# A change to a kernel

A Trainium2 kernel in raw Bass. Each change is traced through the code before it is run; then its result is given, and at the end why.

## The inputs

From the reference program:

~~~python
kernel_name = 'mk_sandwich_d1_jaxref_r2_9a5a61'
~~~

The reference program's inputs, by name, type and shape:

~~~text
L0_attn_x: float32 [2, 4096, 512]
L0_attn_w_qkv: float32 [1536, 512]
L0_attn_w_proj: float32 [512, 512]
L0_attn_b_proj: float32 [512]
L0_ffn_Wq: float32 [512, 512]
L0_ffn_Wk: float32 [512, 512]
L0_ffn_Wv: float32 [512, 512]
L0_ffn_Wqa: float32 [512, 64]
L0_ffn_Wqb: float32 [64, 512]
L0_ffn_Wka: float32 [512, 64]
L0_ffn_Wkb: float32 [64, 512]
L0_ffn_Wg1a: float32 [512, 16]
L0_ffn_Wg1b: float32 [16, 512]
L0_ffn_bg1: float32 [512]
L0_ffn_Wg2a: float32 [512, 16]
L0_ffn_Wg2b: float32 [16, 512]
L0_ffn_bg2: float32 [512]
L0_ffn_We: float32 [512, 4]
L0_ffn_Wga: float32 [512, 64]
L0_ffn_Wgb: float32 [64, 512]
L0_ffn_norm_w: float32 [64]
L0_ffn_Wo: float32 [512, 512]
~~~

## The kernel

This version passes the check below. Parts that the changes do not touch are left out, as marked.

~~~python
import concourse.bass as bass
from concourse import mybir
from contextlib import ExitStack
BATCH, SEQ, C = 2, 4096, 512
P = 128
KT = C // P
TILES = SEQ // P
GT = 4
GROUPS = TILES // GT
ALL = BATCH * TILES
ALL_GROUPS = BATCH * GROUPS
H1, D1 = 16, 32
H2, D2 = 8, 64
PAIRS = H2 // 2
NEXP = 4
# ... lines 16 to 24 left out
W_SCALE = 64.0
QZ_SCALE = 64.0
TINY = 1e-30
LS_SCALE = 16.0
# ... lines 29 to 40 left out
L_COLS = 2 * P + NEXP
def sandwich_kernel(nc, x_d, wqkv_d, wproj_d, bproj_d, wb_d, wl_d, ws_d, wo_d, nw_d, consts_d, out_d):
# ... lines 43 to 52 left out
    with ExitStack() as ctx:
        def sb(name, *shape, dt=f32):
            return ctx.enter_context(nc.sbuf_tensor(name, [P, *shape], dt))
# ... lines 56 to 58 left out
        wl = sb("wl", 2, KT, L_COLS, dt=f16)
# ... lines 60 to 65 left out
        ident16 = sb("ident16", P, dt=f16)
# ... lines 67 to 71 left out
        mix = [sb("mix0", 2, KT, C, dt=f16), sb("mix1", 2, KT, C, dt=f16)]
        bias16 = sb("bias16", C, dt=f16)
        rk, ksum_q = sb("rk", BATCH, KT), sb("ksum_q", BATCH, KT)
        kden = sb("kden", BATCH, KT, P)
# ... lines 76 to 91 left out
        xn8 = cut(2 * GT, 2 * C, dt=f16)
        xT4 = cut(2, 2, KT, GT * P, dt=f16)
# ... lines 94 to 103 left out
        xnT, qz16 = cut(2, KT, P, dt=f16), cut(2, KT, P, dt=f16)
# ... lines 105 to 115 left out
        sil, x1 = cut(2, C, own=1), cut(2, C, own=1)
# ... lines 117 to 119 left out
        xr = cut(2, C, own=1)
        loaded_at = max(cursor[1], KT * 3 * C + KT * L_COLS + 5 * C)
        cursor[1] = loaded_at
        xb, qb, ob = cut(2, C, own=1), cut(2, KT, P, own=1), cut(2, C, own=1)
# ... lines 124 to 140 left out
        exs = sb("exs", 2, PAIRS, PATHS, 2)
        og, og16, ogT = sb("og", C), sb("og16", 2, C, dt=f16), sb("ogT", 2, KT, P, dt=f16)
        junk = sb("junk", C)
        same_c, same_d = sb("same_c", P), sb("same_d", P, dt=f16)
        ones16 = sb("ones16", P, dt=f16)
        centred16, halves16 = sb("centred16", P, dt=f16), sb("halves16", 2, dt=f16)
# ... lines 147 to 153 stand in the diff
        st1, mv1 = sb("st1", 6), sb("mv1", 2)
        ones = sb("ones", 1)
        lmax, ldiff, lexp, lsum, rr, rq = sb("lmax", 1), sb("ldiff", 4), sb("lexp", 4), sb("lsum", 1), sb("rr", 1), sb("rq", 1)
        lscore, lab, m4, hm = sb("lscore", 4), sb("lab", 1), sb("m4", 2, 4), sb("hm", NEXP, 2, dt=f16)
        kmax, ksum, krec, kfac = sb("kmax", H2), sb("ksum", H2), sb("krec", H2), sb("kfac", H2)
        oms, oln, ors = sb("oms", H2), sb("oln", H2), sb("ors", H2)
        psum = ctx.enter_context(nc.psum_tensor("psum", [P, 8, 512], f32))
        bank = [psum[:, i, :] for i in range(8)]
        bank16 = [x.bitcast(f16) for x in bank]
        sems = {}
        def S(name):
            if name not in sems:
# ... lines 166 to 179 stand in the diff
        }
        for names in CREDITS.values():
            for name in names:
                S(name)
        def cur(n):
            return n + 2
        def prev(n):
            return n + 1
        def loads(n, p):
            return (n - p) * 8 + 16
        def wait_alone(eng, sem, value):
            eng.wait_ge(sem, value)
            eng.nop(nofuse=True)
# ... lines 193 to 196 left out
        def _(sp):
            def load_tile(u, slot):
                sp.dma_start(x4[:, slot, :], x_t[bass.ds(u, 1), :, :].rearrange("a p c -> (a p) c")).then_inc(S(f"x4{slot}_in"), 16)
            def load(j, p):
                sp.dma_start(xb[:, p, :], x_p[bass.ds(j, 1), p, :, :].rearrange("a p c -> (a p) c")).then_inc(S(f"xb{p}_in"), 16)
                sp.dma_start(qb[:, p, :, :].rearrange("p a b -> p (a b)"),
                             q_p[bass.ds(j, 1), p, :, :].rearrange("a p c -> (a p) c")).then_inc(S(f"qb{p}_in"), 16)
            def turn_xn(n):
                wait_alone(sp, S("q1_pe"), prev(n))
                wait_alone(sp, S("xn_ok"), cur(n))
                sp.dma_start_transpose(xnT.rearrange("p x a b -> p (x a) b"), xn.rearrange("p x c -> p (x c)")).then_inc(S("xnT_in"), 16)
            def turn_og(n):
                wait_alone(sp, S("wo_pe"), prev(n))
                wait_alone(sp, S("og_ok"), cur(n))
                sp.dma_start_transpose(ogT[:, :, :, :].rearrange("p x a b -> p (x a) b"),
                                       og16[:, :, :].rearrange("p x c -> p (x c)")).then_inc(S("ogT_in"), 16)
            def store(j, p):
                wait_alone(sp, S("out_ok"), cur(j * 2 + p))
                sp.dma_start(out_p[bass.ds(j, 1), p, :, :].rearrange("a p c -> (a p) c"), ob[:, p, :]).then_inc(S(f"out{p}"), 16)
            sp.dma_start(cst[:, :], consts_d).then_inc(S("consts_in"), 16)
            for k in range(KT):
# ... lines 218 to 257 stand in the diff
        @block.tensor
        def _(pe):
            mm = nc.tensor.matmul
            for name in CREDITS["tensor"]:
                pe.sem_inc(S(name), 1)
            pe.wait_ge(S("setup"), 1)
            def mm3(out, lhs, rhs, start, stop):
# ... lines 265 to 299 stand in the diff
                pe.wait_ge(S("labi_ok"), cur(n))
                pe.wait_ge(S("am2_ok"), prev(n))
                mm(bank[6][:, 0:P], ones16[:, :], lab_i[:, :], start=True, stop=True).then_inc(S("rx_pe"), 1)
# ... lines 303 to 307 left out
            def gates(n):
                pe.wait_ge(S("low_ok"), cur(n))
                pe.wait_ge(S("am1_ok"), prev(n))
# ... lines 311 to 332 left out
            def project_q2(n):
                pe.wait_ge(S("ls_ok"), cur(n))
                second(bank[4], 2, 3).then_inc(S("q2_pe"), 1)
            def project_q1(n):
                pe.wait_ge(S("ls_ok"), cur(n))
                wide(n, 5, 0, "q1_pe")
            def cumulate(n, back):
# ... lines 340 to 350 left out
            def half_sums(n):
# ... lines 352 to 367 left out
            def scores(n, path):
# ... lines 369 to 375 left out
                last.then_inc(S("a_pe"), 1)
            def state_products(n, p, ahead):
                pe.wait_ge(S("vm_ok"), cur(n))
                pe.wait_ge(S("exs_ok"), cur(n))
                for pr in range(PAIRS):
                    for odd in range(2):
                        h = 2 * pr + odd
# ... lines 383 to 391 stand in the diff
                                  k2g[:, h * D2:(h + 1) * D2], vm[:, :, h * D2:(h + 1) * D2], start=True, stop=True)
                last.then_inc(S("u_pe"), 1)
            by_row = bank[7].rearrange("p (f o r d) -> p f o r d", f=2, o=2, r=2)
            def inter_sparse(n, front):
                pe.wait_ge(S("state_ok"), cur(n))
                pe.wait_ge(S("q2T_ok"), cur(n))
                pe.wait_ge(S("am1_ok"), cur(n))
                pe.wait_ge(S("carry_ok"), cur(n))
# ... lines 400 to 428 left out
            def out_mm(n, back):
                pe.wait_ge(S("ogT_in"), n * 16 + 17)
                if back:
                    pe.wait_ge(S("osum_ok"), cur(n + 1))
                else:
                    pe.wait_ge(S("out_ok"), prev(n))
# ... lines 435 to 450 stand in the diff
                    intra(m, mp)
                if front:
# ... lines 453 to 488 stand in the diff
                               k == 0, k == KT - 1)
# ... lines 490 to 496 stand in the diff
                               k == 0, k == KT - 1)
                last.then_inc(S("q_pe"), 1)
            def moments(g, p, t, first, final):
                pe.wait_ge(S("kl_ok"), cur(g * GT + t))
                if first and g > 0:
                    pe.wait_ge(S("moment_ok"), 2)
                for j in range(KT):
                    for x, y_, begins, ends in ((0, 0, True, False), (0, 1, False, False), (1, 0, False, True)):
# ... lines 505 to 515 stand in the diff
                if b == 0:
                    pe.wait_ge(S("kacc_ok"), cur(ALL - 1))
                for g in range(KT):
                    for x in range(2):
                        last = mm(bank[0][:, b * KT + g:b * KT + g + 1], kacc[b][:, x, g * P:(g + 1) * P], ones[:, :],
# ... lines 521 to 530 left out
            def mixing(b):
# ... lines 532 to 534 left out
                    pe.wait_ge(S("moment_ok"), 2 * BATCH)
                else:
# ... lines 537 to 544 stand in the diff
                group(g + 1, 0)
            group(GROUPS - 1, 1, final=True)
            group(GROUPS, 0, first=True)
# ... lines 548 to 577 stand in the diff
        def _(act):
            ac = nc.scalar.activation
# ... lines 580 to 583 left out
            for k in range(KT):
                act.wait_ge(S(f"wqk{k}_in"), 16)
                ac(wqk[:, 0, k, :], w_in[:, k, :], ACT.Copy, scale=W_SCALE).then_inc(S("wqk_high"), 1)
            act.wait_ge(S("setup"), 1)
            def rstd_of(n, k, src, eps):
                ac(junk[:, :], src, ACT.Square, accum_out=ss[:, k, :]).then_inc(S(f"ss{k}_ok"), 1)
                act.wait_ge(S(f"ss{k}_ok"), n + 1)
                ac(lnv[:, k, :], ss[:, k, :], ACT.Ln, bias=eps[:, :], scale=1.0 / C).then_inc(S(f"lnv{k}_ok"), 1)
                act.wait_ge(S(f"lnv{k}_ok"), n + 1)
                ac(rstd[:, k, :], lnv[:, k, :], ACT.Exp, scale=-0.5).then_inc(S(f"rstd{k}"), 1)
# ... lines 594 to 609 stand in the diff
                act.wait_ge(S("rstd1"), n + 1)
                act.wait_ge(S("xnT_in"), n * 16 + 1)
                ac(xn[:, 0], x1[:, p, :], ACT.Copy, scale=rstd[:, 1, :]).then_inc(S("xnh_ok"), 1)
# ... lines 613 to 624 stand in the diff
                up, down = slice(0, LORA), slice(LORA, P)
                parts = bank[7][:, 0:2 * P].rearrange("p (x c) -> p x c", x=2)
                ac(low[up, 0:4:2, :], parts[up], ACT.Copy, scale=LOW_SCALE)
                ac(low[down, 1, :], parts[down, 0, :], ACT.Identity, bias=one_rows[down, :], scale=LOW_SCALE)
                ac(low[down, 3, :], parts[down, 1, :], ACT.Copy, scale=LOW_SCALE).then_inc(S("low1_ok"), 1)
            def front_label(n):
                act.wait_ge(S("lab_ok"), n + 1)
                act.wait_ge(S("rx_pe"), prev(n))
                ac(lab_i[:, :], ident16[:, :], ACT.Copy, scale=lab[:, :]).then_inc(S("labi_ok"), 1)
            def front_router(n):
                act.wait_ge(S("ldiff_ok"), cur(n))
                ac(lexp[:, :], ldiff[:, :], ACT.Exp, scale=1.0 / W_SCALE, accum_out=lsum[:, :]).then_inc(S("lexp_ok"), 1)
# ... lines 637 to 646 left out
            def front_sig_high(n):
                act.wait_ge(S("ls_ok"), cur(n))
                ac(ls16[:, 0].rearrange("p a b -> p (a b)"), logsig[:, 0:2, :].rearrange("p a b -> p (a b)"), ACT.Copy,
                   scale=LS_SCALE).then_inc(S("lsh_ok"), 1)
            def front_sig(n):
                ac(logsig[:, 2, :], logsig[:, 2, :], ACT.Exp).then_inc(S("sig_ok"), 1)
# ... lines 653 to 655 left out
            def front_ke(n):
                act.wait_ge(S("kd_ok"), cur(n))
                ac(kd, kd, ACT.Exp).then_inc(S("ke_ok"), 1)
# ... lines 659 to 667 left out
            def front_exs(n, p):
                act.wait_ge(S("sum_pe"), cur(n))
                act.wait_ge(S("state_ok"), prev(n))
                ac(exs[:, p, :, :, :].rearrange("p a b c -> p (a b c)"), bank[1][:, 0:PAIRS * 10], ACT.Exp,
                   scale=1.0 / LS_SCALE).then_inc(S("exs_ok"), 1)
# ... lines 673 to 680 left out
            def back_square(n):
                act.wait_ge(S("osum_ok"), cur(n))
                act.wait_ge(S("oms_ok"), prev(n))
                ac(osq, osum, ACT.Square).then_inc(S("osq_ok"), 1)
            def back_rms(n):
                act.wait_ge(S("oms_ok"), n + 2)
                ac(oln[:, :], oms[:, :], ACT.Ln, bias=zero_eps[:, :], scale=1.0 / D2).then_inc(S("oln_ok"), 1)
                act.wait_ge(S("oln_ok"), n + 1)
                act.wait_ge(S("on_ok"), prev(n))
                ac(ors[:, :], oln[:, :], ACT.Exp, scale=-0.5).then_inc(S("ors_ok"), 1)
            def back_og_high(n):
                act.wait_ge(S("ogf_ok"), cur(n))
                act.wait_ge(S("ogT_in"), n * 16 + 1)
                ac(og16[:, 0, :], og[:, :], ACT.Copy).then_inc(S("ogh_ok"), 1)
# ... lines 695 to 736 stand in the diff
                act.wait_ge(S("xmv_ok"), u + 1)
# ... lines 738 to 747 stand in the diff
                act.wait_ge(S("kacc_ok"), prev(u))
                ac(k16[:, 0, :], bank[2], ACT.Relu).then_inc(S("kh_ok"), 1)
            def query(g, m):
                if m == 0:
                    act.wait_ge(S("q4_out"), g * (16 * GT) + 1)
                act.wait_ge(S("q_pe"), g * KT + m + 2)
                ac(q4[:, :, m, :], bank[3].rearrange("p (t c) -> p t c", t=GT), ACT.Relu,
                   scale=1.0 / W_SCALE).then_inc(S("q_read"), 1)
            def high(u, slot, moments_before=None):
                act.wait_ge(S("xf_ok"), cur(u))
                if moments_before is not None:
                    act.wait_ge(S("moment_pe"), prev(moments_before))
                ac(xn8[:, slot, 0:C], xf, ACT.Copy).then_inc(S("xh_ok"), 1)
            def store_q(g):
                wait_alone(act, S("q_read"), g * KT + KT + 1)
# ... lines 763 to 765 left out
            def group(g, p, ahead=True, more=True):
                for t in range(GT):
                    next_p, next_t = (1 - p, t + 1) if t < GT - 1 else (p, 0)
                    go = more if t == GT - 1 else ahead
                    now = g * GT + t
# ... lines 771 to 778 stand in the diff
                store_q(g)
            def keep_moments(b):
                act.wait_ge(S("moment_pe"), cur(b * TILES + TILES - 1))
# ... lines 782 to 785 left out
            def mixed(b):
                act.wait_ge(S("ctx_ok"), (6, 8)[b])
                for g in range(KT):
                    act.wait_ge(S("mix_pe"), b * KT + g + 1)
                    ac(mix_f[:, b, g, :], bank[MIX_BANKS[b][g]], ACT.Copy, scale=rk[:, b, g:g + 1]).then_inc(S("mix_f_ok"), 1)
# ... lines 791 to 798 stand in the diff
            keep_moments(0)
            with act.Fori(GROUPS, ALL_GROUPS - 2, 2) as g:
                group(g, 0)
                group(g + 1, 1)
            group(ALL_GROUPS - 2, 0, more=False)
            group(ALL_GROUPS - 1, 1, ahead=False, more=False)
            keep_moments(1)
# ... lines 806 to 821 stand in the diff
                wait_alone(act, S("out_ok"), cur(ALL - 2 + p))
                act.dma_start(out_p[bass.ds(ALL // 2 - 1, 1), p, :, :].rearrange("a p c -> (a p) c"),
# ... lines 824 to 975 left out
        def _(dve):
# ... lines 977 to 990 left out
            for k in range(KT):
                dve.wait_ge(S(f"wqk{k}_in"), 16)
# ... lines 993 to 1001 left out
            def split(n, dst, src, high, done):
# ... lines 1003 to 1014 stand in the diff
            def back_masks(n):
                dve.wait_ge(S("a_pe"), n * 2 + 2)
                dve.wait_ge(S("o_pe"), prev(n))
                for odd in range(2):
                    last = ve.tensor_tensor(am1[:, odd, :, :], bank[(2, 5)[odd]].rearrange("p (a b) -> p a b", a=PAIRS),
                                            causal.unsqueeze(1).to_broadcast([P, PAIRS, P]), ALU.mult)
                last.then_inc(S("am1_ok"), 1)
            def back_masks2(n):
                dve.wait_ge(S("a_pe"), n * 2 + 3)
                dve.wait_ge(S("am_ok"), prev(n))
                for odd in range(2):
                    last = ve.tensor_tensor(am2[:, odd, :, :], bank[(4, 6)[odd]].rearrange("p (a b) -> p a b", a=PAIRS),
                                            same_c[:, :].unsqueeze(1).to_broadcast([P, PAIRS, P]), ALU.mult)
                last.then_inc(S("am2_ok"), 1)
# ... lines 1029 to 1039 left out
            def back_carry(n, reset):
                if reset:
                    ve.memset(carryx, 0.0).then_inc(S("carry_ok"), 1)
                    return
                for half in range(2):
                    last = ve.tensor_tensor(carryx[:, 2 * half:2 * half + 2, :], bank[3 * half].rearrange("p (r c) -> p r c", r=2),
                                            statex[:, 2 * half:2 * half + 2, :], ALU.add)
                last.then_inc(S("carry_ok"), 1)
# ... lines 1048 to 1053 left out
                ve.tensor_scalar(to, of[:, :, 0, :], m4[:, p, 0:1], None, ALU.mult).then_inc(S("sel_ok"), 1)
                for e in range(1, NEXP):
                    dve.wait_ge(S("sel_ok"), n * 4 + e)
                    ve.scalar_tensor_tensor(to, of[:, :, e, :], m4[:, p, e:e + 1], to, ALU.mult, ALU.add).then_inc(S("sel_ok"), 1)
            def back_join(n):
                dve.wait_ge(S("o_pe"), cur(n))
                dve.wait_ge(S("sel_ok"), n * 4 + 4)
                ve.tensor_tensor(osum, bank[7], osum, ALU.add).then_inc(S("osum_ok"), 1)
            def front_low(n):
                dve.wait_ge(S("low1_ok"), cur(n))
# ... lines 1064 to 1066 left out
                minus = (ALU.mult, ALU.subtract)
                ve.scalar_tensor_tensor(low[down, 0:4:2, :], parts[up], LOW_SCALE, low[up, 0:4:2, :], *minus)
                ve.scalar_tensor_tensor(low[g_low, 1, :], parts[g, 0, :], LOW_SCALE, low[g, 1, :], *minus)
                ve.tensor_scalar(low[g_copy, 1, :], parts[g, 0, :], LOW_SCALE, None, ALU.mult)
# ... lines 1071 to 1077 stand in the diff
                ve.tensor_scalar(ldiff[:, :], logits, lmax[:, :], None, ALU.subtract).then_inc(S("ldiff_ok"), 1)
            def front_label(n):
                dve.wait_ge(S("lscore_ok"), n + 1)
                ve.reduce_max(lab[:, :], lscore[:, :], X).then_inc(S("lab_ok"), 1)
            def front_onehot(n, p):
                dve.wait_ge(S("lab_ok"), n + 1)
                dve.wait_ge(S("vm_ok"), prev(n))
                ve.tensor_scalar(m4[:, p, :], score, lab[:, :], None, ALU.is_equal).then_inc(S("m4_ok"), 1)
                dve.wait_ge(S("m4_ok"), n + 1)
                dve.wait_ge(S("sum_pe"), prev(n))
                ve.tensor_tensor(hm[:, :, :], wide(m4[:, p, :], 2), halves.unsqueeze(1).to_broadcast([P, NEXP, 2]), ALU.mult).then_inc(S("hm_ok"), 1)
# ... lines 1089 to 1099 left out
            def front_logsig(n):
                dve.wait_ge(S("ln_ok"), cur(n))
                dve.wait_ge(S("sum_pe"), prev(n))
                dve.wait_ge(S("sil_ok"), prev(n))
                ve.scalar_tensor_tensor(flat(logsig), psum[:, 4:7, :].rearrange("p a b -> p (a b)"), 0.0, gch,
                                        ALU.min, ALU.subtract).then_inc(S("ls_ok"), 1)
            def front_sil(n, p, again):
                dve.wait_ge(S("sig_ok"), cur(n))
                if again:
                    dve.wait_ge(S("ogf_ok"), n)
                ve.tensor_tensor(sil[:, p, :], bank[6], logsig[:, 2, :], ALU.mult).then_inc(S("sil_ok"), 1)
# ... lines 1111 to 1122 left out
            def front_kfac(n):
                dve.wait_ge(S("ke_ok"), cur(n))
                ve.reduce_sum(ksum[:, :], heads(kd), X).then_inc(S("ksum_ok"), 1)
                dve.wait_ge(S("ksum_ok"), n + 1)
                ve.reciprocal(krec[:, :], ksum[:, :]).then_inc(S("krec_ok"), 1)
                dve.wait_ge(S("krec_ok"), n + 1)
                ve.tensor_scalar(kfac[:, :], krec[:, :], rr[:, :], None, ALU.mult).then_inc(S("kfac_ok"), 1)
# ... lines 1130 to 1138 left out
                ve.scalar_tensor_tensor(q2g, bank[4], rq[:, :], ep2, ALU.mult, ALU.mult).then_inc(S("q2g_ok"), 1)
            def front_decay(n, p):
# ... lines 1141 to 1151 stand in the diff
                dve.wait_ge(S("y_pe"), prev(n))
                split(n, qz16.rearrange("p x a b -> p x (a b)"), qz[:, :], "qzh_ok", "qz_ok")
            def back_norm(n):
                dve.wait_ge(S("osq_ok"), cur(n))
                ve.reduce_sum(oms[:, :], heads(osq), X).then_inc(S("oms_ok"), 1)
            def back_out(n, p):
                dve.wait_ge(S(f"out{p}"), (n - p) * 8 + 1)
                dve.wait_ge(S("rstd2"), n + 1)
                dve.wait_ge(S("x1m_ok"), cur(n))
                ve.scalar_tensor_tensor(ob[:, p, :], bank[7], rstd[:, 2, :], xr[:, p, :], ALU.mult, ALU.add).then_inc(S("out_ok"), 1)
# ... lines 1162 to 1175 stand in the diff
                    front_masks(n)
                if back:
# ... lines 1178 to 1209 stand in the diff
                ve.bn_stats(st1[:, :], x4[:, t, :]).then_inc(S("xst_ok"), 1)
                wait_alone(dve, S("xst_ok"), u + 1)
                ve.bn_aggr(mv1[:, :], st1[:, :]).then_inc(S("xmv_ok"), 1)
            def tile_normed(g, p, t):
                u = g * GT + t
                dve.wait_ge(S("xrstd_ok"), u + 1)
                ve.tensor_scalar(xf, x4[:, t, :], mv1[:, 0:1], rstd1[:, :], ALU.subtract, ALU.mult).then_inc(S("xf_ok"), 1)
                dve.wait_ge(S("xf_ok"), cur(u))
                dve.wait_ge(S("xh_ok"), cur(u))
                ve.tensor_tensor(xn8[:, p * GT + t, C:2 * C], xf, xn8[:, p * GT + t, 0:C], ALU.subtract).then_inc(S("xn8_ok"), 1)
# ... lines 1220 to 1222 left out
            def group(g, p, ahead=True, more=True):
# ... lines 1224 to 1272 left out
            dve.wait_ge(S("mix_f_ok"), KT)
            ve.tensor_scalar(flat(mix[0][:, 0]), mix_flat, W_SCALE, None, ALU.mult).then_inc(S("mix_ok"), 1)
            dve.wait_ge(S("mix_ok"), 1)
            ve.scalar_tensor_tensor(flat(mix[0][:, 1]), mix_flat, W_SCALE, flat(mix[0][:, 0]), ALU.mult, ALU.subtract).then_inc(S("mix_ok"), 1)
            dve.wait_ge(S("mix_ok"), 2)
            ahead_qz(0, 0, 0)
# ... lines 1279 to 1302 stand in the diff
def layouts(i):
    import numpy as np
# ... lines 1305 to 1316 left out
    for gate, (w, bias) in enumerate((("L0_ffn_Wg1b", "L0_ffn_bg1"), ("L0_ffn_Wg2b", "L0_ffn_bg2"))):
# ... lines 1318 to 1343 left out
        "wl": tiles(low),
# ... lines 1345 to 1360 left out
~~~

## The check

Each version is built for the chip and then run in the instruction-level simulator with its race detector on. The run must end, and the outputs must be finite and agree with the reference within bounds. A version can fail by a data race, a semaphore race, a deadlock, NaN or inf, wrong values, a read of memory that it has not written, or a refusal by the build. The simulator fills memory that was never written with NaN and refuses most reads of bytes that still belong to an earlier tile.

## Change 1, to the kernel above

~~~diff
--- before.py
+++ after.py
@@ -147,7 +147,7 @@
         lab_i = sb("lab_i", P, dt=f16)
         eps_z, eps_y = sb("eps_z", 1), sb("eps_y", 1)
         ss = sb("ss", 3, 1)
-        xmean, wsum = sb("xmean", 2, 1), sb("wsum", KT)
+        xmean, xkeep, wsum = sb("xmean", 2, 1), sb("xkeep", 1), sb("wsum", KT)
         lnv = sb("lnv", 3, 1)
         rstd = sb("rstd", 3, 1)
         lnv1, rstd1 = sb("lnv1", 1), sb("rstd1", 1)
@@ -166,14 +166,14 @@
                 sems[name] = ctx.enter_context(nc.semaphore(name))
             return sems[name]
         CREDITS = {
-            "scalar": ["xT4_full", "kh_ok", "q_read", "xh_ok",
+            "scalar": ["kh_ok", "q_read", "xh_ok",
                        "low1_ok", "labi_ok", "lexp_ok", "abs_ok", "ex_ok", "ln_ok", "sig_ok",
                        "v_ok", "ke_ok", "e1_ok", "e2_ok", "exs_ok", "q1T_ok", "k1T_ok", "q2T_ok", "k2T_ok",
                        "osq_ok", "z_ok", "ogh_ok", "xc_ok", "xnh_ok", "x1m_ok"],
             "vector": ["xn8_ok", "xf_ok", "kl_ok", "low_ok", "x1_ok", "xn_ok", "am1_ok", "am2_ok", "carry1_ok", "carry_ok", "ldiff_ok",
                        "same_ok", "osum_ok", "ls_ok", "lsl_ok", "sil_ok", "kd_ok", "k1g_ok", "q1g_ok", "q2g_ok",
                        "qz_ok", "out_ok", "hm_ok"],
-            "tensor": ["xT4_pe", "q_pe", "k_pe", "moment_pe", "y_pe", "tr_pe", "a_pe", "u_pe", "low_pe",
+            "tensor": ["q_pe", "k_pe", "moment_pe", "y_pe", "tr_pe", "a_pe", "u_pe", "low_pe",
                        "ix_pe", "inter_pe", "rx_pe", "route_pe", "g_pe", "o_pe", "k2_pe", "q1_pe", "q2_pe", "cum1_pe", "cum_pe", "sum_pe",
                        "den_pe", "wo_pe", "v_pe"],
             "gpsimd": ["kacc_ok", "am_ok", "vm_ok", "kr_ok", "k2g_ok", "state_ok", "on_ok", "ogf_ok", "og_ok"],
@@ -218,40 +218,53 @@
                 sp.dma_start(w_in[:, k, :], wqkv_d[:, k, 0:2 * C]).then_inc(S(f"wqk{k}_in"), 16)
             for name in ("q4_out", "out0", "out1", "ogT_in", "xnT_in"):
                 sp.sem_inc(S(name), 1)
+            def turn_tile(g, p, t):
+                wait_alone(sp, S("xn8_ok"), cur(g * GT + t))
+                sp.dma_start_transpose(xT4[:, p, :, :, t * P:(t + 1) * P].rearrange("p x k c -> p (x k) c"),
+                                       xn8[:, p * GT + t, :]).then_inc(S(f"xT{t}_in"), 16)
+            def turn_group(g, p, busy=True, more=True):
+                for t in range(GT):
+                    wait_alone(sp, S("xf_ok"), cur(g * GT + t))
+                    if more:
+                        load_tile((g + 1) * GT + t, t)
+                    if busy:
+                        wait_alone(sp, S("k_pe"), cur((g - 1) * GT + t))
+                    turn_tile(g, p, t)
             for t in range(GT):
                 load_tile(t, t)
-            wait_alone(sp, S("xf_ok"), cur(0))
-            load_tile(GT, 0)
-            with sp.Fori(0, ALL_GROUPS - 2) as g:
-                for t in range(1, GT + 1):
-                    wait_alone(sp, S("xf_ok"), cur(g * GT + t))
-                    load_tile(g * GT + t + GT, t % GT)
-            for t in range(1, GT):
-                wait_alone(sp, S("xf_ok"), cur((ALL_GROUPS - 2) * GT + t))
-                load_tile((ALL_GROUPS - 1) * GT + t, t)
+            turn_group(0, 0, busy=False)
+            with sp.Fori(1, ALL_GROUPS - 3, 2) as g:
+                turn_group(g, 1)
+                turn_group(g + 1, 0)
+            turn_group(ALL_GROUPS - 3, 1)
+            turn_group(ALL_GROUPS - 2, 0)
+            turn_group(ALL_GROUPS - 1, 1, more=False)
             wait_alone(sp, S("q4_out"), 16 * GT * ALL_GROUPS + 1)
+            def reload(j, p):
+                wait_alone(sp, S("x1_ok"), j * 2 + p)
+                wait_alone(sp, S("qz_ok"), j * 2 + p)
+                load(j, p)
             for p in range(2):
                 load(0, p)
             turn_xn(0)
             for p in range(2):
-                wait_alone(sp, S("x1_ok"), 2 + p)
-                wait_alone(sp, S("qz_ok"), 2 + p)
-                load(1, p)
-                turn_xn(1 + p)
+                reload(1, p)
+            turn_xn(1)
+            reload(2, 0)
+            turn_xn(2)
+            reload(2, 1)
             turn_og(0)
-            with sp.Fori(2, ALL // 2) as j:
+            with sp.Fori(1, ALL // 2 - 2) as j:
                 for p in range(2):
-                    wait_alone(sp, S("x1_ok"), j * 2 + p)
-                    wait_alone(sp, S("qz_ok"), j * 2 + p)
-                    load(j, p)
-                    store(j - 2, p)
-                    turn_xn(j * 2 + p - 1)
-                    turn_og(j * 2 + p - 3)
-            store(ALL // 2 - 2, 0)
-            turn_xn(ALL - 1)
-            turn_og(ALL - 3)
-            store(ALL // 2 - 2, 1)
-            turn_og(ALL - 2)
+                    turn_xn(j * 2 + p + 1)
+                    store(j - 1, p)
+                    reload(j + 2, p)
+                    turn_og(j * 2 + p - 1)
+            for n in range(ALL - 4, ALL):
+                if n + 1 < ALL:
+                    turn_xn(n + 1)
+                store((n - 2) // 2, n % 2)
+                turn_og(n - 1)
             turn_og(ALL - 1)
             for p in range(2):
                 wait_alone(sp, S(f"out{p}"), BATCH * (TILES // 2 * 16) + 1)
@@ -265,35 +278,36 @@
                 mm(out, lhs(0), rhs(0), start=start, stop=False)
                 mm(out, lhs(0), rhs(1), start=False, stop=False)
                 return mm(out, lhs(1), rhs(0), start=False, stop=stop)
-            def den(n, p, b, ahead=True, back=True):
+            def den(n, p, b, at=0, back=True):
                 pe.wait_ge(S(f"qb{p}_in"), loads(n, p))
-                if back:
-                    pe.wait_ge(S("sel_ok"), (n - 2) * 4 + 4)
-                if ahead:
-                    pe.wait_ge(S("carry_ok"), n)
+                if at == 0:
+                    pe.wait_ge(S("x1_ok"), prev(n))
+                if back:
+                    pe.wait_ge(S("sel_ok"), (n - 3) * 4 + 4)
+                    pe.wait_ge(S("carry_ok"), n - 1)
                 for g in range(KT):
-                    last = mm(bank[0][:, g * P:(g + 1) * P], kden[:, b, g, :], qb[:, p, g, :], start=True, stop=True)
+                    last = mm(bank[at][:, g * P:(g + 1) * P], kden[:, b, g, :], qb[:, p, g, :], start=True, stop=True)
                 last.then_inc(S("den_pe"), 1)
-            def y_mm(n, b):
+            def y_mm(n, b, at=0):
                 pe.wait_ge(S("qz_ok"), cur(n))
-                mm(bank[0], ones16[:, :], bias16[:, :], start=True, stop=False)
+                mm(bank[at], ones16[:, :], bias16[:, :], start=True, stop=False)
                 for g in range(KT):
-                    last = mm3(bank[0], lambda x: qz16[:, x, g, :], lambda x: mix[b][:, x, g, :], False, g == KT - 1)
+                    last = mm3(bank[at], lambda x: qz16[:, x, g, :], lambda x: mix[b][:, x, g, :], False, g == KT - 1)
                 last.then_inc(S("y_pe"), 1)
-            def low_rank(n, again):
-                pe.wait_ge(S("xnT_in"), n * 16 + 17)
-                if again:
-                    pe.wait_ge(S("osum_ok"), n)
-                    pe.wait_ge(S("out_ok"), n - 1)
+            def low_rank(n):
                 for part in range(2):
                     for g in range(KT):
                         last = mm3(bank[7][:, part * P:(part + 1) * P], lambda x: wl[:, x, g, part * P:(part + 1) * P],
                             lambda x: xnT[:, x, g, :], g == 0, g == KT - 1)
                 last.then_inc(S("low_pe"), 1)
-            def route(n):
-                pe.wait_ge(S("am1_ok"), prev(n))
+            def route(n, out, join):
+                pe.wait_ge(S("xnT_in"), n * 16 + 17)
+                if out:
+                    pe.wait_ge(S("out_ok"), n - 1)
+                elif join:
+                    pe.wait_ge(S("osum_ok"), n)
                 for g in range(KT):
-                    last = mm3(bank[2][:, 0:NEXP], lambda x: xnT[:, x, g, :], lambda x: wl[:, x, g, 2 * P:],
+                    last = mm3(bank[7][:, 2 * P:2 * P + NEXP], lambda x: xnT[:, x, g, :], lambda x: wl[:, x, g, 2 * P:],
                                g == 0, g == KT - 1)
                 last.then_inc(S("route_pe"), 1)
             def label_bc(n):
@@ -383,9 +397,9 @@
                         mm(psum[odd * D2:odd * D2 + D2, 1, pr * D2:(pr + 1) * D2],
                            k1g[:, h * D2:(h + 1) * D2], v[:, p, h * D2:(h + 1) * D2], start=True, stop=True)
                 pe.wait_ge(S("e2_ok"), cur(n))
-                if ahead:
-                    pe.wait_ge(S("x1_ok"), cur(n + 1))
-                for pr in range(PAIRS):
+                for pr in (2, 3, 0, 1):
+                    if pr == 0 and ahead:
+                        pe.wait_ge(S("x1_ok"), cur(n + 2))
                     for odd in range(2):
                         h = 2 * pr + odd
                         last = mm(psum[odd * D2:odd * D2 + D2, 3 * (pr // 2), (pr % 2) * 256:(pr % 2) * 256 + 256],
@@ -435,16 +449,16 @@
                 for g in range(KT):
                     last = mm3(bank[7], lambda x: ogT[:, x, g, :], lambda x: wo[:, x, g, :], g == 0, g == KT - 1)
                 last.then_inc(S("wo_pe"), 1)
-            def step(n, p, b, front=True, back=True, tail=True, ahead=True):
+            def step(n, p, b, front=True, back=True, tail=True, ahead=True, more=True, first=False):
                 m, mp, t = n - 1, 1 - p, n - 2
                 if front:
-                    low_rank(n, tail)
-                    route(n)
                     project_v(n)
                     label_bc(n)
                 if back:
                     inter_sparse(m, front)
                 if front:
+                    if first:
+                        pe.wait_ge(S("x1_ok"), cur(1))
                     gates(n)
                 if back:
                     inter_dense(m, front)
@@ -453,36 +467,28 @@
                     project_k2(n, back)
                     project_k(n, back)
                 if ahead:
-                    den(n + 1, mp, b, back=back)
-                if front:
-                    project_q1(n)
-                if front:
-                    project_q2(n)
-                    cumulate(n, back)
-                if ahead:
-                    y_mm(n + 1, b)
-                if front:
-                    half_sums(n)
+                    den(n + 2, p, b, back=back)
                 if tail:
                     out_mm(t, back)
                 if front:
+                    cumulate(n, back)
+                    project_q1(n)
+                    project_q2(n)
+                    half_sums(n)
+                if ahead:
+                    y_mm(n + 2, b)
+                if front:
                     transposes(n)
                     state_products(n, p, ahead)
+                if front and more:
+                    route(n + 1, tail, back)
+                    low_rank(n + 1)
+                if front:
                     scores(n, 0)
                     scores(n, 1)
-            def transpose4(g, p, t):
-                u = g * GT + t
-                pe.wait_ge(S("xn8_ok"), cur(u))
-                pe.wait_ge(S("xT4_full"), g * GT + max(t, 1))
-                for k in range(KT):
-                    for part in range(2):
-                        at = (part * KT + k) * P
-                        last = nc.tensor.transpose(bank16[t % 2][:, at:at + P],
-                                                   xn8[:, p * GT + t, part * C + k * P:part * C + (k + 1) * P], ident16[:, :])
-                last.then_inc(S("xT4_pe"), 1)
             def keys(g, p, t):
                 u = g * GT + t
-                pe.wait_ge(S("xT4_full"), cur(u))
+                pe.wait_ge(S(f"xT{t}_in"), g * 16 + 16)
                 pe.wait_ge(S("kl_ok"), prev(u))
                 for k in range(KT):
                     last = mm3(bank[2], lambda x: xT4[:, p, x, k, t * P:(t + 1) * P], lambda x: wqk[:, x, k, C:2 * C],
@@ -490,7 +496,8 @@
                 last.then_inc(S("k_pe"), 1)
             def queries(g, p, m):
                 if m == 0:
-                    pe.wait_ge(S("xT4_full"), g * GT + GT + 1)
+                    for t in range(1, GT):
+                        pe.wait_ge(S(f"xT{t}_in"), g * 16 + 16)
                 pe.wait_ge(S("q_read"), g * KT + m + 1)
                 for k in range(KT):
                     last = mm3(bank[3], lambda x: wqk[:, x, k, m * P:(m + 1) * P], lambda x: xT4[:, p, x, k, :],
@@ -505,11 +512,9 @@
                         last = mm(bank[4 + j], xn8[:, p * GT + t, x * C + j * P:x * C + (j + 1) * P], k16[:, y_, :],
                                   start=first and begins, stop=final and ends, skip_group_check=True)
                 last.then_inc(S("moment_pe"), 1)
-            def group(g, p, first=False, final=False, ahead=True):
+            def group(g, p, first=False, final=False):
                 for t in range(GT):
                     keys(g, p, t)
-                    if ahead:
-                        transpose4(g + 1, 1 - p, t)
                     queries(g, p, t)
                     moments(g, p, t, first and t == 0, final and t == GT - 1)
             def key_sums(b):
@@ -537,8 +542,6 @@
                     pe.wait_ge(S("mix_f_ok"), KT)
                 for g in range(KT):
                     mm(bank[MIX_BANKS[b][g]], ctxT[b][:, g, :], wproj[:, g, :], start=True, stop=True).then_inc(S("mix_pe"), 1)
-            for t in range(GT):
-                transpose4(0, 0, t)
             group(0, 0, first=True)
             with pe.Fori(1, GROUPS - 1, 2) as g:
                 group(g, 1)
@@ -548,30 +551,33 @@
             with pe.Fori(GROUPS + 1, ALL_GROUPS - 1, 2) as g:
                 group(g, 1)
                 group(g + 1, 0)
-            group(ALL_GROUPS - 1, 1, final=True, ahead=False)
+            group(ALL_GROUPS - 1, 1, final=True)
             key_sums(0)
             key_sums(1)
             context(0)
             mixing(0)
-            den(0, 0, 0, ahead=False, back=False)
+            den(0, 0, 0, back=False)
             context(1)
+            pe.wait_ge(S("mix_f_ok"), KT)
+            den(1, 1, 0, at=5, back=False)
             pe.wait_ge(S("mix_ok"), 2)
             y_mm(0, 0)
             mixing(1)
+            y_mm(1, 0, at=5)
             pe.wait_ge(S("mix_f_ok"), 2 * KT)
-            step(0, 0, 0, back=False, tail=False)
+            route(0, out=False, join=False)
+            low_rank(0)
+            step(0, 0, 0, back=False, tail=False, first=True)
             step(1, 1, 0, tail=False)
             with pe.Fori(2, TILES - 2, 2) as n:
                 step(n, 0, 0)
                 step(n + 1, 1, 0)
-            step(TILES - 2, 0, 0)
             pe.wait_ge(S("mix1_ok"), 2)
-            step(TILES - 1, 1, 1)
-            with pe.Fori(TILES, ALL - 2, 2) as n:
+            with pe.Fori(TILES - 2, ALL - 2, 2) as n:
                 step(n, 0, 1)
                 step(n + 1, 1, 1)
-            step(ALL - 2, 0, 1)
-            step(ALL - 1, 1, 1, ahead=False)
+            step(ALL - 2, 0, 1, ahead=False)
+            step(ALL - 1, 1, 1, ahead=False, more=False)
             step(ALL, 0, 1, front=False, ahead=False)
             step(ALL + 1, 1, 1, front=False, back=False, ahead=False)
         @block.scalar
@@ -594,16 +600,20 @@
             def to_cols(n, dst, where, k, done):
                 act.wait_ge(S("tr_pe"), n * 4 + 2 + k)
                 ac(dst.rearrange("p a b -> p (a b)"), bank[where], ACT.Copy).then_inc(S(done), 1)
+            def front_mean(n, p):
+                act.wait_ge(S("xmean_ok"), n + 1)
+                ac(xkeep[:, :], xmean[:, p, :], ACT.Copy).then_inc(S("xkeep_ok"), 1)
             def ahead_centre(n, p, again=True):
                 if again:
-                    act.wait_ge(S("x1m_ok"), n)
+                    act.wait_ge(S("xkeep_ok"), n - 1)
                 act.wait_ge(S(f"xb{p}_in"), loads(n, p))
                 ac(junk[:, :], xb[:, p, :], ACT.Copy, scale=1.0 / C, accum_out=xmean[:, p, :]).then_inc(S("xmean_ok"), 1)
                 act.wait_ge(S("xmean_ok"), n + 1)
                 ac(xb[:, p, :], xb[:, p, :], ACT.Identity, bias=xmean[:, p, :], scale=-1.0).then_inc(S("xc_ok"), 1)
-            def ahead_norm1(n):
+            def ahead_norm1(n, at=0):
                 act.wait_ge(S("y_pe"), cur(n))
-                rstd_of(n, 0, bank[0], eps_y)
+                act.wait_ge(S("x1_ok"), prev(n))
+                rstd_of(n, 0, bank[at], eps_y)
             def ahead_norm2(n, p):
                 act.wait_ge(S("x1_ok"), cur(n))
                 rstd_of(n, 1, x1[:, p, :], zero_eps)
@@ -613,12 +623,13 @@
             def front_residual(n, p, again):
                 if again:
                     act.wait_ge(S("out_ok"), n)
-                ac(xr[:, p, :], x1[:, p, :], ACT.Identity, bias=xmean[:, p, :]).then_inc(S("x1m_ok"), 1)
-            def ahead_z(n):
+                act.wait_ge(S("xkeep_ok"), n + 1)
+                ac(xr[:, p, :], x1[:, p, :], ACT.Identity, bias=xkeep[:, :]).then_inc(S("x1m_ok"), 1)
+            def ahead_z(n, at=0):
                 act.wait_ge(S("den_pe"), cur(n))
-                ac(bank[0], bank[0], ACT.Ln, bias=eps_z[:, :]).then_inc(S("zln_ok"), 1)
+                ac(bank[at], bank[at], ACT.Ln, bias=eps_z[:, :]).then_inc(S("zln_ok"), 1)
                 act.wait_ge(S("zln_ok"), n + 1)
-                ac(bank[0], bank[0], ACT.Exp, scale=-1.0).then_inc(S("z_ok"), 1)
+                ac(bank[at], bank[at], ACT.Exp, scale=-1.0).then_inc(S("z_ok"), 1)
             def front_low(n):
                 act.wait_ge(S("low_pe"), cur(n))
                 act.wait_ge(S("q2_pe"), prev(n))
@@ -695,42 +706,45 @@
             def back_norm3(n):
                 act.wait_ge(S("wo_pe"), cur(n))
                 rstd_of(n, 2, bank[7], eps_scaled)
-            def step(n, p, front=True, back=True, tail=True, ahead=True):
+            def step(n, p, front=True, back=True, tail=True, ahead=True, more=True):
                 m, t = n - 1, n - 2
                 if front:
-                    front_low(n)
                     front_label(n)
                     front_v(n, p)
+                    front_mean(n, p)
                 if ahead:
-                    ahead_centre(n + 1, 1 - p)
+                    ahead_centre(n + 2, p)
                 if front:
                     front_gates(n, 0)
                     front_router(n)
                     front_gates(n, 1)
+                    front_ke(n)
+                if back:
+                    back_square(m)
+                if front:
                     front_sig_high(n)
+                    front_sig(n)
                 if ahead:
-                    ahead_z(n + 1)
-                if back:
-                    back_square(m)
-                if front:
-                    front_ke(n)
-                    front_sig(n)
+                    ahead_z(n + 2)
+                if front:
                     front_exps(n)
                 if back:
                     back_rms(m)
-                if ahead:
-                    ahead_norm1(n + 1)
-                if front:
-                    front_exs(n, p)
-                if ahead:
-                    ahead_norm2(n + 1, 1 - p)
                 if tail:
                     back_norm3(t)
                 if front:
+                    front_exs(n, p)
+                    front_residual(n, p, tail)
+                if ahead:
+                    ahead_norm1(n + 2)
+                if front:
                     front_transposed(n)
+                if ahead:
+                    ahead_norm2(n + 2, p)
+                if front:
                     front_transposed2(n)
-                if front:
-                    front_residual(n, p, tail)
+                if front and more:
+                    front_low(n + 1)
                 if back:
                     back_og_high(m)
             def norm_tile(u):
@@ -738,10 +752,6 @@
                 ac(lnv1[:, :], mv1[:, 1:2], ACT.Ln, bias=zero_eps[:, :]).then_inc(S("xlnv_ok"), 1)
                 act.wait_ge(S("xlnv_ok"), u + 1)
                 ac(rstd1[:, :], lnv1[:, :], ACT.Exp, scale=-0.5).then_inc(S("xrstd_ok"), 1)
-            def full4(g, p, t):
-                act.wait_ge(S("xT4_pe"), cur(g * GT + t))
-                ac(xT4[:, p, :, :, t * P:(t + 1) * P].rearrange("p x k c -> p (x k) c"),
-                   bank16[t % 2].rearrange("p (k c) -> p k c", k=2 * KT), ACT.Copy).then_inc(S("xT4_full"), 1)
             def key_high(u):
                 act.wait_ge(S("k_pe"), cur(u))
                 act.wait_ge(S("moment_pe"), prev(u))
@@ -771,8 +781,6 @@
                     if go:
                         norm_tile(now + GT + 1)
                     key_high(now)
-                    if ahead:
-                        full4(g + 1, 1 - p, t)
                     if go:
                         high(now + GT + 1, next_p * GT + next_t, now)
                     query(g, t)
@@ -791,8 +799,6 @@
             for t in range(GT + 1):
                 norm_tile(t)
                 high(t, t)
-                if t < GT:
-                    full4(0, 0, t)
             with act.Fori(0, GROUPS, 2) as g:
                 group(g, 0)
                 group(g + 1, 1)
@@ -806,16 +812,21 @@
             mixed(0)
             ahead_z(0)
             ahead_centre(0, 0, again=False)
+            ahead_z(1, at=5)
             ahead_norm1(0)
+            ahead_centre(1, 1, again=False)
+            ahead_norm2(0, 0)
             mixed(1)
-            ahead_norm2(0, 0)
+            ahead_norm1(1, at=5)
+            ahead_norm2(1, 1)
+            front_low(0)
             step(0, 0, back=False, tail=False)
             step(1, 1, tail=False)
             with act.Fori(2, ALL - 2, 2) as n:
                 step(n, 0)
                 step(n + 1, 1)
-            step(ALL - 2, 0)
-            step(ALL - 1, 1, ahead=False)
+            step(ALL - 2, 0, ahead=False)
+            step(ALL - 1, 1, ahead=False, more=False)
             step(ALL, 0, front=False, ahead=False)
             step(ALL + 1, 1, front=False, back=False, ahead=False)
             for p in range(2):
@@ -1003,12 +1014,12 @@
                 ve.tensor_copy(dst[:, 0], src).then_inc(S(high), 1)
                 dve.wait_ge(S(high), n + 1)
                 ve.tensor_tensor(dst[:, 1], src, dst[:, 0], ALU.subtract).then_inc(S(done), 1)
-            def ahead_residual(n, p, again=True):
+            def ahead_residual(n, p, at=0, again=True):
                 if again:
                     dve.wait_ge(S("x1m_ok"), n)
                 dve.wait_ge(S("rstd0"), n + 1)
                 dve.wait_ge(S("xc_ok"), cur(n))
-                ve.scalar_tensor_tensor(x1[:, p, :], bank[0], rstd[:, 0, :], xb[:, p, :], ALU.mult, ALU.subtract).then_inc(S("x1_ok"), 1)
+                ve.scalar_tensor_tensor(x1[:, p, :], bank[at], rstd[:, 0, :], xb[:, p, :], ALU.mult, ALU.subtract).then_inc(S("x1_ok"), 1)
             def ahead_low(n, p):
                 dve.wait_ge(S("xnh_ok"), cur(n))
                 ve.scalar_tensor_tensor(xn[:, 1], x1[:, p, :], rstd[:, 1, :], xn[:, 0], ALU.mult, ALU.subtract).then_inc(S("xn_ok"), 1)
@@ -1071,7 +1082,8 @@
                 ve.scalar_tensor_tensor(low[up, 3, :], parts[down, 1, :], LOW_SCALE, low[down, 3, :], *minus).then_inc(S("low_ok"), 1)
             def front_router(n):
                 dve.wait_ge(S("route_pe"), cur(n))
-                logits = bank[2][:, 0:NEXP]
+                dve.wait_ge(S("low1_ok"), cur(n))
+                logits = bank[7][:, 2 * P:2 * P + NEXP]
                 ve.reduce_max(lmax[:, :], logits, X).then_inc(S("lmax_ok"), 1)
                 dve.wait_ge(S("lmax_ok"), n + 1)
                 ve.scalar_tensor_tensor(lscore[:, :], logits, lmax[:, :], score, ALU.is_equal, ALU.mult).then_inc(S("lscore_ok"), 1)
@@ -1141,11 +1153,12 @@
                 dve.wait_ge(S("exs_ok"), cur(n))
                 dve.wait_ge(S("state_ok"), prev(n))
                 ve.tensor_tensor(decay[:, :, :], exs[:, 1 - p, :, :, 1], exs[:, p, :, :, 0], ALU.mult).then_inc(S("decay_ok"), 1)
-            def ahead_qz(n, p, b):
+            def ahead_qz(n, p, b, at=0):
                 dve.wait_ge(S("z_ok"), cur(n))
+                dve.wait_ge(S("qz_ok"), prev(n))
                 for g in range(KT):
                     last = ve.scalar_tensor_tensor(qz[:, g * P:(g + 1) * P], qb[:, p, g, :], ksum_q[:, b, g:g + 1],
-                                                   bank[0][:, g * P:(g + 1) * P], ALU.mult, ALU.mult)
+                                                   bank[at][:, g * P:(g + 1) * P], ALU.mult, ALU.mult)
                 last.then_inc(S("qzf_ok"), 1)
             def ahead_qz_split(n):
                 dve.wait_ge(S("qzf_ok"), n + 1)
@@ -1162,14 +1175,14 @@
             def step(n, p, b, front=True, back=True, tail=True, ahead=True, reset=False):
                 m, mp, t = n - 1, 1 - p, n - 2
                 if back:
-                    back_masks(m)
                     back_carry1(m, reset)
-                    back_masks2(m)
+                    back_carry(m, reset)
                 if front:
                     front_router(n)
                     front_label(n)
                 if back:
-                    back_carry(m, reset)
+                    back_masks(m)
+                    back_masks2(m)
                 if front:
                     front_low(n)
                     front_onehot(n, p)
@@ -1178,32 +1191,31 @@
                     back_select(m, mp)
                 if front:
                     front_prob(n)
-                    front_logsig(n)
                 if back:
                     back_join(m)
                 if front:
                     front_kmax(n)
                     front_kdiff(n)
+                    front_logsig(n)
+                if back:
+                    back_norm(m)
+                if front:
+                    front_kfac(n)
                     front_lslow(n)
+                    front_sil(n, p, tail)
                 if ahead:
-                    ahead_qz(n + 1, mp, b)
-                    ahead_qz_split(n + 1)
-                if front:
-                    front_kfac(n)
-                    front_sil(n, p, tail)
-                if back:
-                    back_norm(m)
+                    ahead_qz(n + 2, p, b)
+                    ahead_qz_split(n + 2)
                 if front:
                     front_gated_1(n)
                     front_gated_q2(n)
-                if ahead:
-                    ahead_residual(n + 1, mp)
+                if tail:
+                    back_out(t, p)
                 if front:
                     front_decay(n, p)
                 if ahead:
-                    ahead_low(n + 1, mp)
-                if tail:
-                    back_out(t, p)
+                    ahead_residual(n + 2, p)
+                    ahead_low(n + 2, p)
             def tile_stats(g, t):
                 u = g * GT + t
                 dve.wait_ge(S(f"x4{t}_in"), g * 16 + 16)
@@ -1279,24 +1291,28 @@
             ahead_qz_split(0)
             key_blocks(1)
             context_blocks(1)
+            ahead_qz(1, 1, 0, at=5)
+            ahead_qz_split(1)
             ve.memset(carry0, 0.0)
             ve.memset(carryx, 0.0).then_inc(S("carry_zero"), 1)
             dve.wait_ge(S("carry_zero"), 1)
             ahead_residual(0, 0, again=False)
             ahead_low(0, 0)
+            ahead_residual(1, 1, at=5, again=False)
+            ahead_low(1, 1)
             step(0, 0, 0, back=False, tail=False)
             step(1, 1, 0, tail=False)
             with dve.Fori(2, TILES - 2, 2) as n:
                 step(n, 0, 0)
                 step(n + 1, 1, 0)
-            step(TILES - 2, 0, 0)
+            step(TILES - 2, 0, 1)
             step(TILES - 1, 1, 1)
             step(TILES, 0, 1, reset=True)
             step(TILES + 1, 1, 1)
             with dve.Fori(TILES + 2, ALL - 2, 2) as n:
                 step(n, 0, 1)
                 step(n + 1, 1, 1)
-            step(ALL - 2, 0, 1)
+            step(ALL - 2, 0, 1, ahead=False)
             step(ALL - 1, 1, 1, ahead=False)
             step(ALL, 0, 1, front=False, ahead=False)
             step(ALL + 1, 1, 1, front=False, back=False, ahead=False)
~~~

### Trace

1. Hunks in order.
- SBUF adds `xkeep`, 4 bytes per partition.
- Credits drop `xT4_full` and `xT4_pe`.
- SP: `turn_tile` DMA-transposes `xn8` into `xT4` (semaphores `xT0_in`..`xT3_in`). The phase-two loop order is `turn_xn`, store, reload, `turn_og`.
- PE: `den` and `y_mm` take a bank `at` and run for tile n+2. `route` moves from bank 2 to bank 7 columns 256..259. `route` and `low_rank` of n+1 stand late in step n, just before its `scores`. `state_products` does heads pr 2,3 first. `transpose4` goes. The prologue handles tiles 0 and 1 (banks 0 and 5).
- ACT: `front_mean`; ahead stages at n+2; `full4` goes; new order.
- DVE: carry first; router waits `low1_ok`; `ahead_qz` waits `qz_ok`; residual at n+2.

2. Does the new transpose deliver the old layout? The source is `xn8[:, slot, :]`, [128,1024] fp16. The destination has eight 128-column blocks (x k), and block i holds the transpose of columns 128i..128i+127. `transpose4` wrote `part*KT+k` in the same order. x stride 2048 and k stride 512 merge. The Trainium skill's DMA engines page requires a HWDGE queue, a 2-byte dtype and an SBUF destination, and two transpose streams must not overlap. All printed transposes issue from SP, so there is one stream.

3. `xT4` reuse. `turn_tile(g,p,t)` follows `wait_alone(sp, S("k_pe"), cur((g-1)*GT+t))`. Slot p last belonged to group g-2; all its queries precede keys(g-1,t) on PE, whose matmuls complete in program order. g=1 writes slot 1, which no earlier group used, and g=0 needs no `k_pe` wait. `keys` waits `g*16+16` on `xT{t}_in`; queries with m==0 wait t=1..3, and t=0 was waited by keys(g,0). turn(g+1,t) needs k_pe(g,t), which needed xT{t}(g), so never two transfers share one semaphore.

4. `xn8` reuse. high(now+5) overwrites tile now-3 after `moment_pe` prev(now), so moments(now-3) are done. Those follow keys(now-3), which waited for its transpose. The DMA read has finished.

5. Phase-one cycle? At ACT now=(g-1,3), norm_tile wants tile (g+1,0). Its load comes in turn_group(g,0) after xf(g,0), behind k_pe(g-2,3) and xn8(g-1,3), all earlier. queries(g,0) wants xT3(g), which needs k_pe(g-1,3) and xn8(g,3), normalised at now=(g-1,2). No cycle. Groups run 0, 1..12 by the loop (1,3,..,11), then 13, 14, 15, with matching parity.

6. Startup, phase two. ACT: z(0), centre(0), z(1), norm1(0), centre(1), norm2(0), mixed(1), norm1(1), norm2(1), low(0). DVE: qz(0), ..., qz(1), split(1), x1(0), low(0), x1(1). split(1) needs `y_pe` 2, that is y(0), which needs qz(0) and mix. norm2(0) needs x1(0), which stands after qz(1); z(1) is earlier on ACT and den(1) earlier on PE. norm2(1) needs `xnT_in` 17; `turn_xn(0)` waits only a q1 credit and xn(0). reload(1,1) needs x1_ok 3, independent of xnT. It proceeds.

7. Bank 5 at startup: does mixing(1) write it while tile 1 lives there? `MIX_BANKS` is left out, so the line cannot be checked. den(1) waits `mix_f_ok` KT, after the reads of mixing(0). `pe.wait_ge(S("x1_ok"), cur(1))` (value 3) precedes gates(0). The bank of project_v is not printed either.

8. Bank 0 in a middle step, n=10. den(12) waits x1_ok 13 (x1(11)), sel_ok (12-3)*4+4=40 (select(9)), carry_ok 11 (carry(9): ten increments plus one credit). z(12), qz(12), y(12) after qz_ok(12), norm1(12), x1(12). state_products then waits x1_ok cur(12)=14 before pr 0, the first pair in bank 0; pairs 2,3 go to bank 3. At n=62 `ahead` is false, but x1(63) was awaited in step 61.

9. Bank 7. route(11) in step 10 waits out_ok 10, that is out(8), the tile of this step's out_mm; step 0 waits neither, step 1 waits osum_ok 2. Could DVE read logits while PE or ACT is in the bank? `dve.wait_ge(S("low1_ok"), cur(n))` puts it behind low_rank and ACT's read. `low_rank` starts new groups after route's has finished; only bits are cleared, the logits stay. The router precedes DVE `front_low`, so `low_ok` covers its read. Guards inside `inter_sparse` are left out.

10. Double buffers. `x1[p]` for n+2: residual waits x1m_ok n+2, that is front_residual(n), which waits out_ok n (out(n-2)). DVE has back_out(n-2) before it, and ACT has norm3 before front_residual. `xb`/`qb` reload for n+4 waits x1_ok and qz_ok n+4, tile n+2 consumed. `xn` for n+2 waits xnT_in (n+2)*16+1, turn(n+1), which needs q1(n). Consistent.

11. `xkeep`: written by front_mean(n), waited by `xkeep_ok` n+1 in front_residual. Its previous reader, front_residual(n-1), is on the same FIFO. In steady state x1m_ok(n-1) also reaches ACT through x1_ok(n+1). At n=63 step 62 has no ahead part; there the order comes through `low1_ok` of front_low(63), issued after front_residual(62), then DVE's router and `lab_ok`, which front_label(63) awaits before front_mean(63). A read followed by a later write on a strict FIFO engine is not the stale read-after-write the skill warns about. `xf` at DVE startup after `full4` went is ordered by DVE's own wait on `xst_ok`, raised by the bn_stats between the read and the next write. Both retain a small doubt.

12. Step order cycles. DVE kdiff comes before logsig; ACT ke before square, then sig_high. square(m) needs join(m), before kmax on DVE. back_norm(m) after logsig needs square, which needs only join. sil needs sig, then qz needs z(n+2), needing den, issued before out_mm. PE q1/q2 need ls_ok, produced earlier. back_out needs norm3, before exs on ACT; decay needs exs and half_sums, emitted before y. front_low(n+1) needs low_pe, behind x1(n+2), already possible. It drains.

13. SP ranges: the loop has j=1..29, so reload reaches 31, stores tiles 0..57; the tail n=60..63 stores 58..61 and turns xn 61..63, og 59..62, then 63. Loop iteration n=2 stores tile 0; iteration 59 stores 57 and turns og 58. ACT stores the last two. Iteration n needs turn_og(n-2) first; og_high(n-2) ends ACT step n-1, after front_low(n), whose xnT(n) was turned earlier in that iteration. No cycle.

14. Batch switch: y and den for tile 32 come in step 30; PE's loop from 30 uses b=1, DVE `step(TILES - 2, 0, 1)` agrees, and mix1_ok is awaited. `cumulate` now precedes q1 and q2; its banks are left out.

15. Weighed: every printed wait has a matching count and no cycle appears. The riskiest new access is logits in bank 7, closed by the `low1_ok` wait and the out_ok wait in `route`. Residual doubt lies in bank 5 against unseen `MIX_BANKS`, removed am1 wait before project_v, and same-engine overwrites. A pass is the likelier forecast.

Verdict before the run: it passes the check (chance of passing: 70 in 100).

### Result

The version passed the check. It also gave the right result on a Trainium2 chip.

## Why change 1 passed

A near version failed with a data race:

~~~text
PsumBankConflict: PSUM bank conflict (core 0): Activation READ(psum) and the earlier PE WRITE(psum) both use PSUM bank 7, partitions 0-31, and nothing orders them: the earlier instruction is PE instruction #2430 and engine Activation is only synchronized with PE instructions through #2418.
Prior Instruction I-2080 :  PE Matmult out=[dt.float32@psum_set+3840:[[4096, 128], [1, 4]]] in=[dt.float16@wl_set+1036:[[2080, 128], [1, 4]], dt.float16@region_set+2944:[[26120, 128], [1, 128]]] start_tensor_calc=False stop_tensor_calc=True tile_size=(128, 128) tile_position=(0, 0)  update:S[route_pe]++1
[cut]
~~~

From that version to this one:

~~~diff
--- before.py
+++ after.py
@@ -295,5 +295,11 @@
                     last = mm3(bank[at], lambda x: qz16[:, x, g, :], lambda x: mix[b][:, x, g, :], False, g == KT - 1)
                 last.then_inc(S("y_pe"), 1)
-            def low_rank(n, out, join):
+            def low_rank(n):
+                for part in range(2):
+                    for g in range(KT):
+                        last = mm3(bank[7][:, part * P:(part + 1) * P], lambda x: wl[:, x, g, part * P:(part + 1) * P],
+                            lambda x: xnT[:, x, g, :], g == 0, g == KT - 1)
+                last.then_inc(S("low_pe"), 1)
+            def route(n, out, join):
                 pe.wait_ge(S("xnT_in"), n * 16 + 17)
                 if out:
@@ -301,10 +307,4 @@
                 elif join:
                     pe.wait_ge(S("osum_ok"), n)
-                for part in range(2):
-                    for g in range(KT):
-                        last = mm3(bank[7][:, part * P:(part + 1) * P], lambda x: wl[:, x, g, part * P:(part + 1) * P],
-                            lambda x: xnT[:, x, g, :], g == 0, g == KT - 1)
-                last.then_inc(S("low_pe"), 1)
-            def route(n):
                 for g in range(KT):
                     last = mm3(bank[7][:, 2 * P:2 * P + NEXP], lambda x: xnT[:, x, g, :], lambda x: wl[:, x, g, 2 * P:],
@@ -482,6 +482,6 @@
                     state_products(n, p, ahead)
                 if front and more:
-                    low_rank(n + 1, tail, back)
-                    route(n + 1)
+                    route(n + 1, tail, back)
+                    low_rank(n + 1)
                 if front:
                     scores(n, 0)
@@ -566,6 +566,6 @@
             y_mm(1, 0, at=5)
             pe.wait_ge(S("mix_f_ok"), 2 * KT)
-            low_rank(0, out=False, join=False)
-            route(0)
+            route(0, out=False, join=False)
+            low_rank(0)
             step(0, 0, 0, back=False, tail=False, first=True)
             step(1, 1, 0, tail=False)
@@ -1083,4 +1083,5 @@
             def front_router(n):
                 dve.wait_ge(S("route_pe"), cur(n))
+                dve.wait_ge(S("low1_ok"), cur(n))
                 logits = bank[7][:, 2 * P:2 * P + NEXP]
                 ve.reduce_max(lmax[:, :], logits, X).then_inc(S("lmax_ok"), 1)
~~~

The riskiest place is PSUM bank 7, where the logits now stand beside the low-rank product. `step` calls `route(n + 1, tail, back)` before `low_rank(n + 1)`, so the `low_pe` increment comes from a later matmul than route's last. Matmuls complete in program order (the Trainium skill's TensorE page), so ACT's `act.wait_ge(S("low_pe"), cur(n))` in `front_low` covers both writers.

The near version ran `low_rank` first. Its `low_pe` left route's 12 matmuls uncovered while ACT could already read the bank. The message fits: `route_pe` and offset 3840 = 7*512 + 256 name route's output, and 2430 - 2418 = 12, so ACT was synchronised only up to the matmul before route. The ACT read is likely `front_low`'s, since the message is cut.

The columns differ (0..255 against 256..259), but the deciding rule, in both the message and the skill's PSUM page, goes by bank and quadrant.

The added `dve.wait_ge(S("low1_ok"), cur(n))` keeps DVE's logits reads behind low_rank's writes and ACT's reads. In the near version `route_pe` came after low_rank's writes and covered them, but nothing printed ordered DVE's logits reads against ACT's reads of the bank; that fault alone is not run. In a middle step the next PE use of the bank, `inter_dense`, stands behind the wait in `inter_sparse` for `am1_ok`, which DVE raises after the router.

The trace in hindsight. The forecast was right. Step 9 decided it: it closed DVE's read with `low1_ok` and bank reuse with `out_ok` or `osum_ok`. It never named the pair that failed nearby, ACT's `front_low` read against route's write, nor that `low_pe` now follows route.

Step 12 is false in "which needs only join": `back_square` also waits `oms_ok` at `prev(n)`, met by the previous tile's norm.

The simulator pass settles for the checker the doubts on bank 5, the removed `am1_ok` wait before `project_v`, and the overwrites of `xkeep` and `xf`. The chip run gave the right result but proves no ordering. Steps 7 and 14 and the guards within `inter_sparse` in step 9 rested on left-out lines.

To carry over. When two matmul groups share a PSUM bank and quadrant, check that each reader's waits cover, directly or through another engine, every group issued there that does not itself wait for the reader, even if the reader touches other columns. Check too that readers on two engines are ordered against each other.
